# Skewing the patch-filter stage by one unit: reordered schedules on ScalarE, VectorE and TensorE

A Trainium2 kernel in raw Bass, reviewed for correctness before it was run.

## The reference

~~~python
import numpy as np
import jax
import jax.numpy as jnp
def _softmax(x, axis=-1):
    return jax.nn.softmax(x, axis=axis)
def _gelu(x):
    return jax.nn.gelu(x, approximate=True)
def _silu(x):
    return jax.nn.silu(x)
def _sigmoid(x):
    return jax.nn.sigmoid(x)
def _layernorm(x, axis=-1, eps=1e-5):
    m = jnp.mean(x, axis=axis, keepdims=True)
    v = jnp.var(x, axis=axis, keepdims=True)
    return (x - m) / jnp.sqrt(v + eps)
def _scatter_add(tgt, idx, src, axis=0):
    return tgt.at[idx].add(src)
def _segment_sum(src, seg, n):
    return jax.ops.segment_sum(src, seg, n)
kernel_name = 'mk_conv_preact_d1_conv_nchw64_92bac9'
def setup_inputs(seed: int = 0):
    np.random.seed(seed)
    _w = jnp.asarray
    def _rec_inputs():
        import jax
        import jax.numpy as jnp
        _gk = jax.random.key(seed)
        x = -0.000125 + 0.9999 * jax.random.normal(jax.random.fold_in(_gk, 1), (8, 64, 256, 256), jnp.float32)
        return x
    x = _rec_inputs()
    def _L0_conv_setup():
        import jax, jax.numpy as jnp
        import numpy as np
        P = 4
        key = jax.random.key(seed)
        k = jax.random.split(key, 6)
        B, C, H, W, HID = (8, 64, 256, 256, 256)
        return {'x': jax.random.normal(k[0], (B, C, H, W), dtype=jnp.float32), 'w1': jax.random.normal(k[1], (HID, C), dtype=jnp.float32) * 0.05, 'b1': jax.random.normal(k[2], (HID,), dtype=jnp.float32) * 0.05, 'w2': jax.random.normal(k[3], (C, HID), dtype=jnp.float32) * 0.05, 'b2': jax.random.normal(k[4], (C,), dtype=jnp.float32) * 0.05, 'cweight': jax.random.normal(k[5], (P, P // 2 + 1, C, 2), dtype=jnp.float32)}
    _L0_conv_all = _L0_conv_setup()
    _L0_conv_in = {k: v for k, v in _L0_conv_all.items() if k in ('w1', 'b1', 'w2', 'b2', 'cweight', )}
    del _L0_conv_all
    return {
        "x": x,
        "L0_conv_w1": _L0_conv_in["w1"],
        "L0_conv_b1": _L0_conv_in["b1"],
        "L0_conv_w2": _L0_conv_in["w2"],
        "L0_conv_b2": _L0_conv_in["b2"],
        "L0_conv_cweight": _L0_conv_in["cweight"],
    }
def reference(x, L0_conv_w1, L0_conv_b1, L0_conv_w2, L0_conv_b2, L0_conv_cweight):
    import jax
    import jax.numpy as jnp
    def _L0_conv_ref(x, w1, b1, w2, b2, cweight):
        import jax, jax.numpy as jnp
        import numpy as np
        P = 4
        h = jnp.einsum('bchw,oc->bohw', x, w1) + b1[None, :, None, None]
        h = jax.nn.gelu(h, approximate=False)
        y = jnp.einsum('bchw,oc->bohw', h, w2) + b2[None, :, None, None]
        b, c, H, W = y.shape
        y = y.reshape(b, c, H // P, P, W // P, P).transpose(0, 2, 4, 3, 5, 1)
        yf = jnp.fft.rfft2(y.astype(jnp.float32), axes=(3, 4), norm='ortho')
        w = cweight[..., 0] + 1j * cweight[..., 1]
        yf = yf * w
        y = jnp.fft.irfft2(yf, s=(P, P), axes=(3, 4), norm='ortho')
        y = y.transpose(0, 5, 1, 3, 2, 4).reshape(b, c, H, W)
        return y.astype(x.dtype)
    def _gn(v, G=32, eps=1e-5):
        B_, C_, H_, W_ = v.shape
        g = v.reshape(B_, G, C_ // G, H_, W_)
        m = jnp.mean(g, axis=(2, 3, 4), keepdims=True)
        s = jnp.var(g, axis=(2, 3, 4), keepdims=True)
        return ((g - m) / jnp.sqrt(s + eps)).reshape(v.shape)
    def _ln_c(v, eps=1e-6):
        m = jnp.mean(v, axis=1, keepdims=True)
        s = jnp.var(v, axis=1, keepdims=True)
        return (v - m) / jnp.sqrt(s + eps)
    def _ln_t(v, eps=1e-5):
        m = jnp.mean(v, axis=-1, keepdims=True)
        s = jnp.var(v, axis=-1, keepdims=True)
        return (v - m) / jnp.sqrt(s + eps)
    def _to_tokens(v):
        B_, C_, H_, W_ = v.shape
        return v.reshape(B_, C_, H_ * W_).transpose(0, 2, 1)
    def _from_tokens(t, like):
        B_, C_, H_, W_ = like.shape
        return t.transpose(0, 2, 1).reshape(B_, C_, H_, W_)
    x = x + _L0_conv_ref(_gn(x), L0_conv_w1, L0_conv_b1, L0_conv_w2, L0_conv_b2, L0_conv_cweight)
    return x
_drawn_inputs = setup_inputs
def setup_inputs(seed=0):
    import zlib
    import numpy as np
    out = dict(_drawn_inputs(seed))
    spreads = {}
    factors = {}
    for name, (base, spread) in spreads.items():
        noise = np.random.default_rng([zlib.crc32(name.encode()), seed]).standard_normal(out[name].shape)
        drawn = base * np.exp(spread * noise) if base else spread * noise
        out[name] = jnp.asarray(drawn.astype(out[name].dtype))
    for name, factor in factors.items():
        out[name] = (out[name] * factor).astype(out[name].dtype)
    return out
~~~

## The kernel before

This version passed the check below.

~~~python
from contextlib import ExitStack
import numpy as np
import concourse.bass as bass
from concourse import mybir
F32 = mybir.dt.float32
F32R = mybir.dt.float32r
ALU = mybir.AluOpType
ACT = mybir.ActivationFunctionType
B, C, H, W, HID = 8, 64, 256, 256, 256
PATCH = 4
GROUPS = 32
EPS = 1e-5
P = 128
KH = HID // P
NI = 2
ROWS = 2 * PATCH
UW = ROWS // NI * W
CW = UW // 2
UNITS = H // ROWS
PAIRS = UNITS // 2
RING = UNITS + 4
NQ = 2 * (W // PATCH)
STAT = 6
CONSTS = 7
TAPS = 16
def filter_tables():
    table = np.zeros((NI, 24, 2 * TAPS))
    r = np.arange(PATCH)
    for u in range(PATCH):
        for v in range(PATCH // 2 + 1):
            for z in range(2):
                angle = 2 * np.pi * (u * r[:, None] + v * r[None, :]) / PATCH
                taps = (np.cos(angle) if z == 0 else -np.sin(angle)) / PATCH**2
                if v == 1:
                    taps = 2 * taps
                for n in range(TAPS):
                    al, be, t, to = (n >> 3) & 1, (n >> 2) & 1, (n >> 1) & 1, n & 1
                    for i in range(NI):
                        for other in range(2):
                            io = i ^ other
                            d, e = (io - i) & 1, (to - t) & 1
                            sign = (-1) ** (al * (io < i) + be * (to < t))
                            k = sum((-1) ** (al * a + be * s) * taps[d + 2 * a, e + 2 * s]
                                    for a in range(2) for s in range(2))
                            table[i, u * 6 + v * 2 + z, other * TAPS + n] = sign * k / 4
    return np.round(table * 64) / 64
def program(nc, x, w1t, b1t, w2t, b2t, cwt, table, masks, out):
    ctx = ExitStack()
    with ctx:
        def sb(name, shape, dt=F32):
            return ctx.enter_context(nc.sbuf_tensor(name, shape, dt))
        def ps(name, shape):
            return ctx.enter_context(nc.psum_tensor(name, shape, F32))
        def sem(name):
            return ctx.enter_context(nc.semaphore(name))
        ring = sb("ring", [P, RING, UW])
        xcut = sb("xcut", [P, 2, NI, CW], F32R)
        hid = sb("hid", [P, 2, KH, NI, CW])
        ycopy = sb("ycopy", [P, 2 * W])
        eo = sb("eo", [P, 2, UW // 2])
        vin = sb("vin", [P, 2, 2, 2, NQ])
        zcopy = sb("zcopy", [P, UW // 2])
        gj = sb("gj", [P, 2, 2, 2, NQ])
        conv = sb("conv", [P, UW])
        taps = sb("taps", [P, TAPS, P])
        w1 = sb("w1", [P, HID])
        w1s = sb("w1s", [P, HID])
        w1hi = sb("w1hi", [P, HID], F32R)
        w1lo = sb("w1lo", [P, HID], F32R)
        w2 = sb("w2", [P, KH, C])
        b1 = sb("b1", [P, KH])
        b2 = sb("b2", [P, 1])
        cw = sb("cw", [24, C])
        tab = sb("tab", [24, NI, 2 * TAPS])
        mask = sb("mask", [P, 2, P])
        diag = sb("diag", [P, 2 * TAPS])
        stats = sb("stats", [P, UNITS, 2 * STAT])
        mv = sb("mv", [P, 2])
        part = sb("part", [P, 1])
        swapped = sb("swapped", [P, 1])
        rows = sb("rows", [P, 1])
        buddy = sb("buddy", [P, 1])
        mean = sb("mean", [P, 1])
        nmean = sb("nmean", [P, 1])
        var = sb("var", [P, 1])
        rstd = sb("rstd", [P, 1])
        nhalf = sb("nhalf", [P, 1])
        hps = ps("hps", [P, KH, NI, CW])
        yps = ps("yps", [P, 2, CW])
        zps = ps("zps", [P, 2, 2, 2, NQ])
        consts_in = sem("consts_in")
        x_in = [sem("x_in0"), sem("x_in1")]
        x_out = [sem("x_out0"), sem("x_out1")]
        diag_ready = sem("diag_ready")
        diag_copied = sem("diag_copied")
        taps_made = sem("taps_made")
        staged = sem("staged")
        scaled = sem("scaled")
        mm1_done = sem("mm1_done")
        gelu_done = sem("gelu_done")
        mm2_done = sem("mm2_done")
        ycopied = sem("ycopied")
        y_read = sem("y_read")
        v_ready = sem("v_ready")
        z_ready = sem("z_ready")
        zcopied = sem("zcopied")
        z_read = sem("z_read")
        conv_ready = sem("conv_ready")
        added = sem("added")
        xhi_done = sem("xhi_done")
        nmean_ready = sem("nmean_ready")
        var_ready = sem("var_ready")
        rstd_ready = sem("rstd_ready")
        x_v = x.rearrange("n c (u r i) w -> n u i c r w", r=ROWS // NI, i=NI)
        out_v = out.rearrange("n c (u r i) w -> n u i c r w", r=ROWS // NI, i=NI)
        block = ctx.enter_context(nc.Block())
        @block.sync
        def _(sp):
            def place(pair, k):
                values = (pair // PAIRS, 2 * (pair % PAIRS) + k, (2 * pair + k) % RING)
                return [v if isinstance(v, int) else sp.snap(v) for v in values]
            def rows_of_ring(slot, i):
                return ring[i * C:(i + 1) * C, bass.ds(slot, 1), :].rearrange("c o (r w) -> c (o r) w", w=W)
            def load(n, u, slot, k):
                for i in range(NI):
                    sp.dma_start(rows_of_ring(slot, i), x_v[n, u, i]).then_inc(x_in[k], 16)
            def store_half(n, u, slot, k, i):
                sp.dma_start(out_v[n, u, i], rows_of_ring(slot, i)).then_inc(x_out[k], 16)
            for k in range(2):
                load(*place(0, k), k)
            for dst, src in ((w1, w1t), (w2, w2t), (b1, b1t), (b2, b2t), (cw, cwt), (tab, table), (mask, masks)):
                sp.dma_start(dst[:], src).then_inc(consts_in, 16)
            with sp.Fori(1, RING // 2) as pair:
                for k in range(2):
                    there = place(pair, k)
                    sp.wait_ge(x_in[k], 32 * pair)
                    load(*there, k)
            with sp.Fori(0, B * PAIRS - RING // 2) as pair:
                for k in range(2):
                    done, following = place(pair, k), place(pair + RING // 2, k)
                    sp.wait_ge(added, 2 * pair + k + 2)
                    store_half(*done, k, 0)
                    sp.wait_ge(x_in[k], 32 * pair + 32 * (RING // 2))
                    store_half(*done, k, 1)
                    sp.wait_ge(x_out[k], 32 * pair + 32)
                    load(*following, k)
            with sp.Fori(B * PAIRS - RING // 2, B * PAIRS) as pair:
                places = [place(pair, k) for k in range(2)]
                for k in range(2):
                    sp.wait_ge(added, 2 * pair + k + 2)
                    store_half(*places[k], k, 0)
                    sp.wait_ge(x_out[1 - k], 32 * pair + 32 * k)
                    store_half(*places[k], k, 1)
            for k in range(2):
                sp.wait_ge(x_out[k], 32 * B * PAIRS)
        @block.gpsimd
        def _(pool):
            def rstd_of_image(n):
                pool.wait_ge(var_ready, n + 1)
                nc.gpsimd.tensor_tensor(rstd[:], var[:], nhalf[:], ALU.pow).then_inc(rstd_ready, 1)
            def add_unit(g):
                slot = ring[:, bass.ds(g % RING, 1), :].rearrange("p o (b j w) -> p (o b) j w", b=2, j=2)
                pool.wait_ge(conv_ready, g + 1)
                nc.gpsimd.tensor_tensor(slot, slot, conv[:].rearrange("p (j b w) -> p b j w", j=2, b=2),
                                        ALU.add).then_inc(added, 1)
            pool.sem_inc(added, 1)
            rstd_of_image(0)
            with pool.Fori(0, UNITS - 2) as g:
                add_unit(g)
            rstd_of_image(1)
            with pool.Fori(1, B - 1) as n:
                with pool.Fori(0, UNITS) as u:
                    add_unit(UNITS * n + u - 2)
                rstd_of_image(n + 1)
            with pool.Fori(UNITS * (B - 1) - 2, UNITS * B) as g:
                add_unit(g)
        @block.scalar
        def _(act):
            def gelu(c, par):
                for k in range(KH):
                    act.wait_ge(mm1_done, KH * c + k + 1)
                    nc.scalar.activation(hid[:, par, k], hps[:, k], ACT.Gelu,
                                         bias=b1[:, k:k + 1]).then_inc(gelu_done, 1)
            def copy_y(g):
                act.wait_ge(mm2_done, 2 * g + 2)
                nc.scalar.activation(ycopy[:].rearrange("p (b w) -> p b w", b=2), yps[:, :, W:2 * W],
                                     ACT.Identity, bias=b2[:, 0:1]).then_inc(ycopied, 1)
            def copy_z(g):
                act.wait_ge(z_ready, g + 1)
                nc.scalar.copy(zcopy[:], zps[:, 1].rearrange("p a b q -> p (a b q)")).then_inc(zcopied, 1)
            def stage_hi(g, par):
                slot = ring[:, bass.ds(g % RING, 1), par * CW:(par + 1) * CW].rearrange("p o f -> p (o f)")
                for i in range(NI):
                    rows = slice(i * C, (i + 1) * C)
                    last = nc.scalar.activation(xcut[rows, par, i], slot[rows], ACT.Identity, bias=nmean[rows, 0:1])
                last.then_inc(xhi_done, 1)
            act.wait_ge(consts_in, 16 * CONSTS)
            act.wait_ge(nmean_ready, 1)
            for par in range(2):
                stage_hi(0, par)
            gelu(0, 0)
            stage_hi(1, 0)
            gelu(1, 1)
            stage_hi(1, 1)
            gelu(2, 0)
            copy_y(0)
            stage_hi(2, 0)
            with act.Fori(1, UNITS * B - 2) as g:
                gelu(2 * g + 1, 1)
                stage_hi(g + 1, 1)
                copy_z(g - 1)
                gelu(2 * g + 2, 0)
                copy_y(g)
                act.wait_ge(nmean_ready, (g + 2) // UNITS + 1)
                stage_hi(g + 2, 0)
            last = UNITS * B - 1
            gelu(2 * last - 1, 1)
            stage_hi(last, 1)
            copy_z(last - 2)
            gelu(2 * last, 0)
            copy_y(last - 1)
            gelu(2 * last + 1, 1)
            copy_z(last - 1)
            copy_y(last)
            copy_z(last)
        @block.vector
        def _(dve):
            V = nc.vector
            def make_taps():
                dve.wait_ge(consts_in, 16 * CONSTS)
                dve.wait_ge(diag_ready, 1)
                V.tensor_copy(diag[:], zps[:, 0, 0, 0, 0:2 * TAPS]).then_inc(diag_copied, 1)
                dve.wait_ge(diag_copied, 1)
                for n in range(TAPS):
                    same = V.tensor_scalar(taps[:, n], mask[:, 0], diag[:, n:n + 1], None, ALU.mult)
                same.then_inc(taps_made, 1)
                dve.wait_ge(taps_made, 1)
                for n in range(TAPS):
                    other = V.scalar_tensor_tensor(taps[:, n], mask[:, 1], diag[:, TAPS + n:TAPS + n + 1],
                                                   taps[:, n], ALU.mult, ALU.add)
                other.then_inc(taps_made, 1)
            def statistics(pair, v, k):
                dve.wait_ge(x_in[k], 32 * pair + 32)
                for h in range(2):
                    V.bn_stats(stats[:, bass.ds(2 * v + k, 1), h * STAT:(h + 1) * STAT],
                                      ring[:, bass.ds((2 * pair + k) % RING, 1), h * CW:(h + 1) * CW])
            def then(ins):
                dve.drain()
            def moments(n):
                def group_sum():
                    V.tensor_copy(swapped[0:C], part[C:P])
                    then(V.tensor_copy(swapped[C:P], part[0:C]))
                    then(V.tensor_tensor(rows[:], part[:], swapped[:], ALU.add))
                    then(V.stream_shuffle(buddy[:], rows[:], [m ^ 1 for m in range(32)]))
                    then(V.tensor_tensor(rows[:], rows[:], buddy[:], ALU.add))
                dve.drain()
                then(V.bn_aggr(mv[:], stats[:].rearrange("p u s -> p (u s)")))
                then(V.tensor_copy(part[:], mv[:, 0:1]))
                group_sum()
                then(V.tensor_scalar(mean[:], rows[:], 0.25, None, ALU.mult))
                then(V.tensor_tensor(part[:], mv[:, 0:1], mean[:], ALU.subtract))
                then(V.scalar_tensor_tensor(part[:], part[:], part[:], mv[:, 1:2], ALU.mult, ALU.add))
                group_sum()
                V.tensor_scalar(nmean[:], mean[:], -1.0, None, ALU.mult).then_inc(nmean_ready, 1)
                V.tensor_scalar(var[:], rows[:], 0.25, EPS, ALU.mult, ALU.add).then_inc(var_ready, 1)
            def scale_w1(n):
                dve.wait_ge(rstd_ready, n + 1)
                then(V.tensor_scalar(w1s[:], w1[:], rstd[:], None, ALU.mult))
                if not (isinstance(n, int) and n == 0):
                    dve.wait_ge(mm1_done, 2 * KH * UNITS * n)
                then(V.tensor_copy(w1hi[:], w1s[:]))
                V.tensor_tensor(w1lo[:], w1s[:], w1hi[:].bitcast(F32), ALU.subtract).then_inc(scaled, 1)
            def rows_of(g, par):
                return ring[:, bass.ds(g % RING, 1), par * CW:(par + 1) * CW].rearrange("p o f -> p (o f)")
            def stage_lo(g, par):
                dve.wait_ge(xhi_done, 2 * g + par + 1)
                for i in range(NI):
                    rows, others = slice(i * C, (i + 1) * C), slice((1 - i) * C, (2 - i) * C)
                    last = V.scalar_tensor_tensor(xcut[others, par, i], rows_of(g, par)[rows], nmean[rows],
                                                  xcut[rows, par, i].bitcast(F32), ALU.add, ALU.subtract)
                last.then_inc(staged, 1)
            def sums_over_j(g):
                dve.wait_ge(ycopied, g + 1)
                for alpha, op in enumerate((ALU.add, ALU.subtract)):
                    last = V.scalar_tensor_tensor(eo[:, alpha].rearrange("p (b w) -> p b w", b=2), yps[:, :, 0:W],
                                                  b2[:, 0:1], ycopy[:].rearrange("p (b w) -> p b w", b=2),
                                                  ALU.add, op)
                last.then_inc(y_read, 1)
            def sums_over_s(g):
                dve.wait_ge(y_read, g + 1)
                e = eo[:].rearrange("p a (q s t) -> p s a t q", s=2, t=2)
                V.tensor_tensor(vin[:, 0], e[:, 0], e[:, 1], ALU.add)
                V.tensor_tensor(vin[:, 1], e[:, 0], e[:, 1], ALU.subtract).then_inc(v_ready, 1)
            def back_over_alpha(g):
                dve.wait_ge(zcopied, g + 1)
                z1 = zcopy[:].rearrange("p (a b q) -> p a b q", a=2, b=2)
                V.tensor_tensor(gj[:, 0], zps[:, 0], z1, ALU.add)
                V.tensor_tensor(gj[:, 1], zps[:, 0], z1, ALU.subtract).then_inc(z_read, 1)
            def back_over_beta(g):
                dve.wait_ge(z_read, g + 2)
                dve.wait_ge(added, g + 1)
                o = conv[:].rearrange("p (j q s t) -> p s j t q", j=2, s=2, t=2)
                V.tensor_tensor(o[:, 0], gj[:, :, 0], gj[:, :, 1], ALU.add)
                V.tensor_tensor(o[:, 1], gj[:, :, 0], gj[:, :, 1], ALU.subtract).then_inc(conv_ready, 1)
            def way_in(g):
                sums_over_j(g)
                sums_over_s(g)
            def way_back(g):
                back_over_alpha(g)
                back_over_beta(g)
            def unit(pair, k, v=None, staging=True):
                g = 2 * pair + k
                sums_over_j(g)
                sums_over_s(g)
                if staging:
                    stage_lo(g + 2, 0)
                if v is not None:
                    statistics(pair + PAIRS, v, k)
                if staging:
                    stage_lo(g + 2, 1)
                way_back(g)
            def last_pair(pair, n, following):
                g = 2 * pair
                if following:
                    for k in range(2):
                        statistics(pair + PAIRS, PAIRS - 1, k)
                    moments(n + 1)
                way_in(g)
                if following:
                    scale_w1(n + 1)
                    for par in range(2):
                        stage_lo(g + 2, par)
                way_back(g)
                unit(pair, 1, staging=following)
            dve.sem_inc(z_read, 1)
            V.memset(nhalf[:], -0.5)
            make_taps()
            with dve.Fori(0, PAIRS) as pair:
                for k in range(2):
                    statistics(pair, pair, k)
            moments(0)
            scale_w1(0)
            for g in range(2):
                for par in range(2):
                    stage_lo(g, par)
            with dve.Fori(0, PAIRS - 1) as v:
                for k in range(2):
                    unit(v, k, v)
            last_pair(PAIRS - 1, 0, True)
            with dve.Fori(1, B - 1) as n:
                with dve.Fori(0, PAIRS - 1) as v:
                    for k in range(2):
                        unit(PAIRS * n + v, k, v)
                last_pair(PAIRS * n + PAIRS - 1, n, True)
            with dve.Fori(0, PAIRS - 1) as v:
                for k in range(2):
                    unit(PAIRS * (B - 1) + v, k)
            last_pair(PAIRS * B - 1, B - 1, False)
        @block.tensor
        def _(pe):
            T = nc.tensor
            def mm1(c, par):
                pe.wait_ge(staged, c + 1)
                for k in range(KH):
                    if not (isinstance(c, int) and c == 0):
                        pe.wait_ge(gelu_done, KH * (c - 1) + k + 1)
                    for w in (w1hi, w1lo):
                        for i in range(NI):
                            last = T.matmul(hps[:, k, i], w[:, k * P:(k + 1) * P], xcut[:, par, i],
                                            start=w is w1hi, stop=w is w1lo)
                    last.then_inc(mm1_done, 1)
            def mm2(c, par):
                pe.wait_ge(gelu_done, KH * c + KH)
                for k in range(KH):
                    for i in range(NI):
                        last = T.matmul(yps[i * C:(i + 1) * C, par], w2[:, k], hid[:, par, k, i],
                                        start=k == 0, stop=k == KH - 1)
                last.then_inc(mm2_done, 1)
            def conv_matmuls(g):
                pe.wait_ge(v_ready, g + 1)
                pe.wait_ge(z_read, g + 1)
                for al in range(2):
                    for be in range(2):
                        for to in range(2):
                            for t in range(2):
                                last = T.matmul(zps[:, al, be, to], taps[:, al * 8 + be * 4 + t * 2 + to],
                                                vin[:, be, al, t], start=t == 0, stop=t == 1)
                last.then_inc(z_ready, 1)
            pe.wait_ge(consts_in, 16 * CONSTS)
            for i in range(NI):
                last = T.matmul(zps[i * C:(i + 1) * C, 0, 0, 0, 0:2 * TAPS], cw[:], tab[:, i], start=True, stop=True)
            last.then_inc(diag_ready, 1)
            pe.wait_ge(scaled, 1)
            mm1(0, 0)
            mm1(1, 1)
            mm2(0, 0)
            mm1(2, 0)
            mm2(1, 1)
            pe.wait_ge(taps_made, 2)
            with pe.Fori(1, UNITS * B - 1) as g:
                mm1(2 * g + 1, 1)
                pe.wait_ge(y_read, g)
                mm2(2 * g, 0)
                conv_matmuls(g - 1)
                pe.wait_ge(scaled, (g + 1) // UNITS + 1)
                mm1(2 * g + 2, 0)
                mm2(2 * g + 1, 1)
            last_unit = UNITS * B - 1
            mm1(2 * last_unit + 1, 1)
            pe.wait_ge(y_read, last_unit)
            mm2(2 * last_unit, 0)
            conv_matmuls(last_unit - 1)
            mm2(2 * last_unit + 1, 1)
            conv_matmuls(last_unit)
def kernel(x, L0_conv_w1, L0_conv_b1, L0_conv_w2, L0_conv_b2, L0_conv_cweight):
    import concourse.bacc as bacc
    from concourse.bass_utils import run_bass_kernel_spmd
    w1t = np.asarray(L0_conv_w1).T
    eye = np.eye(P, dtype=np.float32)
    arrays = {
        "x": np.asarray(x),
        "w1t": np.concatenate([w1t] * NI),
        "b1t": np.asarray(L0_conv_b1).reshape(KH, P).T,
        "w2t": np.asarray(L0_conv_w2).T.reshape(KH, P, C).transpose(1, 0, 2),
        "b2t": np.concatenate([np.asarray(L0_conv_b2)] * NI)[:, None],
        "cwt": np.asarray(L0_conv_cweight).transpose(0, 1, 3, 2).reshape(24, C),
        "table": filter_tables().transpose(1, 0, 2).astype(np.float32),
        "masks": np.stack([eye, np.roll(eye, C, axis=1)], axis=1),
    }
    arrays = {name: np.ascontiguousarray(a) for name, a in arrays.items()}
    nc = bacc.Bacc("TRN2", target_bir_lowering=False, num_devices=1)
    args = [nc.dram_tensor(name, a.shape, mybir.dt.from_np(a.dtype), kind="ExternalInput").ap()
            for name, a in arrays.items()]
    out = nc.dram_tensor("out", (B, C, H, W), F32, kind="ExternalOutput").ap()
    program(nc, *args, out)
    result = run_bass_kernel_spmd(nc, [arrays], core_ids=[0])
    return result.results[0]["out"]
~~~

## The change

The change takes the filter's round trip through PSUM off each unit's critical path. TensorE issues `conv_matmuls(g-1)` after both halves of `mm2`, ScalarE runs `copy_z(g-1)` at the end of its trip, and VectorE runs `way_back(g - 1)` inside unit g. In `unit`, the first half of the staging for unit g+2, `stage_lo(g + 2, 0)`, moves ahead of `sums_over_s`. Added waits on `z_ready` and `conv_ready` replace orderings that the old program order supplied, and the first and last units are peeled to fill and drain the pipeline.

~~~diff
--- before.py
+++ after.py
@@ -207,22 +207,22 @@
             stage_hi(2, 0)
             with act.Fori(1, UNITS * B - 2) as g:
                 gelu(2 * g + 1, 1)
                 stage_hi(g + 1, 1)
-                copy_z(g - 1)
                 gelu(2 * g + 2, 0)
                 copy_y(g)
                 act.wait_ge(nmean_ready, (g + 2) // UNITS + 1)
                 stage_hi(g + 2, 0)
+                copy_z(g - 1)
             last = UNITS * B - 1
             gelu(2 * last - 1, 1)
             stage_hi(last, 1)
-            copy_z(last - 2)
             gelu(2 * last, 0)
             copy_y(last - 1)
+            copy_z(last - 2)
             gelu(2 * last + 1, 1)
+            copy_y(last)
             copy_z(last - 1)
-            copy_y(last)
             copy_z(last)
         @block.vector
         def _(dve):
             V = nc.vector
@@ -287,8 +287,10 @@
                                                   ALU.add, op)
                 last.then_inc(y_read, 1)
             def sums_over_s(g):
                 dve.wait_ge(y_read, g + 1)
+                if not (isinstance(g, int) and g == 0):
+                    dve.wait_ge(z_ready, g)
                 e = eo[:].rearrange("p a (q s t) -> p s a t q", s=2, t=2)
                 V.tensor_tensor(vin[:, 0], e[:, 0], e[:, 1], ALU.add)
                 V.tensor_tensor(vin[:, 1], e[:, 0], e[:, 1], ALU.subtract).then_inc(v_ready, 1)
             def back_over_alpha(g):
@@ -307,19 +309,20 @@
                 sums_over_s(g)
             def way_back(g):
                 back_over_alpha(g)
                 back_over_beta(g)
-            def unit(pair, k, v=None, staging=True):
+            def unit(pair, k, v=None, staging=True, back=True):
                 g = 2 * pair + k
                 sums_over_j(g)
-                sums_over_s(g)
                 if staging:
                     stage_lo(g + 2, 0)
+                sums_over_s(g)
+                if back:
+                    way_back(g - 1)
                 if v is not None:
                     statistics(pair + PAIRS, v, k)
                 if staging:
                     stage_lo(g + 2, 1)
-                way_back(g)
             def last_pair(pair, n, following):
                 g = 2 * pair
                 if following:
                     for k in range(2):
@@ -329,9 +332,9 @@
                 if following:
                     scale_w1(n + 1)
                     for par in range(2):
                         stage_lo(g + 2, par)
-                way_back(g)
+                way_back(g - 1)
                 unit(pair, 1, staging=following)
             dve.sem_inc(z_read, 1)
             V.memset(nhalf[:], -0.5)
             make_taps()
@@ -342,9 +345,11 @@
             scale_w1(0)
             for g in range(2):
                 for par in range(2):
                     stage_lo(g, par)
-            with dve.Fori(0, PAIRS - 1) as v:
+            for k in range(2):
+                unit(0, k, 0, back=k == 1)
+            with dve.Fori(1, PAIRS - 1) as v:
                 for k in range(2):
                     unit(v, k, v)
             last_pair(PAIRS - 1, 0, True)
             with dve.Fori(1, B - 1) as n:
@@ -355,8 +360,10 @@
             with dve.Fori(0, PAIRS - 1) as v:
                 for k in range(2):
                     unit(PAIRS * (B - 1) + v, k)
             last_pair(PAIRS * B - 1, B - 1, False)
+            dve.wait_ge(conv_ready, UNITS * B - 1)
+            way_back(UNITS * B - 1)
         @block.tensor
         def _(pe):
             T = nc.tensor
             def mm1(c, par):
@@ -400,18 +407,18 @@
             with pe.Fori(1, UNITS * B - 1) as g:
                 mm1(2 * g + 1, 1)
                 pe.wait_ge(y_read, g)
                 mm2(2 * g, 0)
-                conv_matmuls(g - 1)
                 pe.wait_ge(scaled, (g + 1) // UNITS + 1)
                 mm1(2 * g + 2, 0)
                 mm2(2 * g + 1, 1)
+                conv_matmuls(g - 1)
             last_unit = UNITS * B - 1
             mm1(2 * last_unit + 1, 1)
             pe.wait_ge(y_read, last_unit)
             mm2(2 * last_unit, 0)
+            mm2(2 * last_unit + 1, 1)
             conv_matmuls(last_unit - 1)
-            mm2(2 * last_unit + 1, 1)
             conv_matmuls(last_unit)
 def kernel(x, L0_conv_w1, L0_conv_b1, L0_conv_w2, L0_conv_b2, L0_conv_cweight):
     import concourse.bacc as bacc
     from concourse.bass_utils import run_bass_kernel_spmd
~~~

## The check

The check is the build for the chip, then a run in the instruction-level simulator with its race detector on. The run must end, and the outputs must be finite and agree with the reference within bounds. The ways it can end:

A. it passes
B. a data race: two accesses to the same memory (SBUF, PSUM or DRAM) that nothing orders, a PSUM bank conflict among them
C. a semaphore race: a wait that different increments can meet, or an increment or clear that is not ordered with a wait and can change what the wait sees
D. deadlock or hang: instructions wait on each other for ever, whether the build finds the cycle, the simulator stops, or the run times out
E. NaN or inf turns up in an output or on the way
F. wrong values: finite, but they differ from the reference by more than the check allows
G. a read of memory that was never written or still holds another tile's data, or an access out of bounds
H. the build refuses the kernel: no space, an operand or instruction that the hardware rules do not allow, or a check of the builder such as low-precision accumulation
I. the chip stops the program with an error

## The review, before the run

**`vin`.** `sums_over_s(g)` writes it and `conv_matmuls(g-1)` reads it. The old `way_back(g-1)` no longer stands between them, but `dve.wait_ge(z_ready, g)` does. `conv_matmuls(g-1)` raises `z_ready` to g, so the write follows the read. Safe.

**`zps`, `zcopy`.** `z_read` starts at 1 and equals g+2 after `back_over_alpha(g)`. `conv_matmuls(g)` waits for g+1, so it follows the reads of unit g-1. `copy_z(g)` waits for `z_ready` g+1, so it cannot overwrite `zcopy` early. ScalarE reads bank 1 and VectorE reads bank 0 only after `zcopied`. No bank conflict.

**`yps`, `ycopy`, `hid`, `hps`, `xcut`.** The relative order of `mm1`, `mm2`, `gelu`, `copy_y` and `stage_hi` is kept. `mm2(2g)` still waits for `y_read` g. `stage_hi(g+2, 0)` still follows `gelu(2g+2)`. Safe.

**`eo`, `gj` on VectorE alone.** From unit 1 on, the `z_read` wait in `back_over_beta(g-1)` covers `sums_over_s(g)` before `sums_over_j(g+1)` rewrites `eo`. Only between units 0 and 1 (`back=False`) does the write-after-read rest on the in-order queue, with two `bn_stats` and two staging operations between. `gj` is covered by the `y_read` wait in the next `sums_over_s`, and at the end by `dve.wait_ge(conv_ready, UNITS * B - 1)`. The peeled start is a small doubt for the race detector.

**Steady state, unit g.**
- `sums_over_j(g)` needs `mm2(2g+1)`, which now precedes `conv_matmuls(g-1)`.
- `stage_lo(g+2, 0)` needs `stage_hi(g+2, 0)`, which precedes `copy_z(g-1)`.
- `conv_matmuls(g-1)` needs `v_ready` g and `z_read` g, both produced in unit g-1.

No cycle inside an ordinary unit. The ring has 36 slots; statistics of unit g+32 need the store of unit g-4, which is long added.

**Image boundary, the least trusted place.** GpSimd's program is unchanged: `rstd_of_image(0)`, then `with pool.Fori(0, UNITS - 2) as g: add_unit(g)`, then `rstd_of_image(1)`. The loop covers units 0 to 29. `add_unit(29)` executes `pool.wait_ge(conv_ready, g + 1)`, that is `conv_ready` ≥ 30. Only after that does GpSimd reach the second `rstd_ready` increment.

`conv_ready` rises only in `back_over_beta`:
- Unit 0 runs with `back=False` and adds nothing.
- Units 1 to 29 run `way_back(0)` to `way_back(28)`, giving 29 increments.
- `last_pair(PAIRS - 1, 0, True)` has g = 30. It does statistics, `moments(1)` and `way_in(30)`, then `scale_w1(1)`.
- `scale_w1(1)` begins with `dve.wait_ge(rstd_ready, n + 1)`, that is `rstd_ready` ≥ 2.
- `way_back(g - 1)`, which is `way_back(29)`, stands after `scale_w1`.

So VectorE waits for `rstd_ready` = 2 with `conv_ready` at 29. GpSimd waits for `conv_ready` = 30 before it can compute that `rstd`. Neither can move.

Before the change unit 29 ended with `way_back(29)`, so `conv_ready` was already 30 and the GpSimd trip count fitted. The skew lowers the count by one, but neither the bound `UNITS - 2` nor the place of `way_back(g - 1)` in `last_pair` was adapted.

The other engines do not break the cycle. TensorE passes `conv_matmuls(29)`: `v_ready` is 30, and `z_read` is 1 + 29 = 30. It then runs `mm1(63)` and stops in trip 31 at `pe.wait_ge(scaled, ...)` for 2. ScalarE stops at `gelu(64, 0)`, waiting for `mm1_done`. SP stops waiting for `added`. None of them increments `conv_ready` or `rstd_ready`.

`way_in(30)` itself completes, so the stop is exactly at `scale_w1(1)`, at the end of the first image.

**Numerics, shapes, build.** No operand, layout, dtype or allocation changes. The new waits are ordinary.

Chances: A 2%, B 6%, C 2%, D 87%, E 0.5%, F 1%, G 0.5%, H 0.5%, I 0.5%.

Forecast: D

## The result

The version failed with a data race.

~~~text
RaceCondition: Single-core race (core 0)
WRITE(eo) without proper synchronization with prior op READ(eo) which is DVE instruction #132, but this WRITE is only synchronized with DVE instructions through #130.
Prior Instruction I-758 : DVE TensorTensor out=[dt.float32@vin_set+512:[[1024, 128], [1, 512]]] in=[dt.float32@eo_set:[[1024, 128], [512, 2], [1, 2], [4, 128]], dt.float32@eo_set+2:[[1024, 128], [512, 2], [1, 2], [4, 128]]] op=AluOpType.subtract  update:S[v_ready]++1
Current Instruction I-766 : DVE TensorScalarPtr wait:S[ycopied]>=2 out=[dt.float32@eo_set:[[1024, 128], [1, 512]]] in=[dt.float32@yps_set:[[1024, 128], [512, 2], [1, 256]], dt.float32@b2_set:[[1, 128], [1, 1]], dt.float32@ycopy_set:[[512, 128], [1, 512]]] op0=AluOpType.add reverse0=False op1=AluOpType.add reverse1=False apply_transpose=False is_tensor_scalar_addr=False is_scalar_tensor_tensor=True is_tensor_tensor_scan=False negate_second_output=False 
~~~

## The repair

A later version passed the same check. Against the failing version:

~~~diff
--- before.py
+++ after.py
@@ -22,6 +22,7 @@
 NQ = 2 * (W // PATCH)
 STAT = 6
 CONSTS = 7
+LAG = 3
 TAPS = 16
 def filter_tables():
     table = np.zeros((NI, 24, 2 * TAPS))
@@ -165,14 +166,14 @@
                                         ALU.add).then_inc(added, 1)
             pool.sem_inc(added, 1)
             rstd_of_image(0)
-            with pool.Fori(0, UNITS - 2) as g:
+            with pool.Fori(0, UNITS - LAG) as g:
                 add_unit(g)
             rstd_of_image(1)
             with pool.Fori(1, B - 1) as n:
                 with pool.Fori(0, UNITS) as u:
-                    add_unit(UNITS * n + u - 2)
+                    add_unit(UNITS * n + u - LAG)
                 rstd_of_image(n + 1)
-            with pool.Fori(UNITS * (B - 1) - 2, UNITS * B) as g:
+            with pool.Fori(UNITS * (B - 1) - LAG, UNITS * B) as g:
                 add_unit(g)
         @block.scalar
         def _(act):
@@ -281,6 +282,8 @@
                 last.then_inc(staged, 1)
             def sums_over_j(g):
                 dve.wait_ge(ycopied, g + 1)
+                if not (isinstance(g, int) and g == 0):
+                    dve.wait_ge(v_ready, g)
                 for alpha, op in enumerate((ALU.add, ALU.subtract)):
                     last = V.scalar_tensor_tensor(eo[:, alpha].rearrange("p (b w) -> p b w", b=2), yps[:, :, 0:W],
                                                   b2[:, 0:1], ycopy[:].rearrange("p (b w) -> p b w", b=2),
@@ -295,6 +298,8 @@
                 V.tensor_tensor(vin[:, 1], e[:, 0], e[:, 1], ALU.subtract).then_inc(v_ready, 1)
             def back_over_alpha(g):
                 dve.wait_ge(zcopied, g + 1)
+                if not (isinstance(g, int) and g == 0):
+                    dve.wait_ge(conv_ready, g)
                 z1 = zcopy[:].rearrange("p (a b q) -> p a b q", a=2, b=2)
                 V.tensor_tensor(gj[:, 0], zps[:, 0], z1, ALU.add)
                 V.tensor_tensor(gj[:, 1], zps[:, 0], z1, ALU.subtract).then_inc(z_read, 1)
@@ -361,7 +366,6 @@
                 for k in range(2):
                     unit(PAIRS * (B - 1) + v, k)
             last_pair(PAIRS * B - 1, B - 1, False)
-            dve.wait_ge(conv_ready, UNITS * B - 1)
             way_back(UNITS * B - 1)
         @block.tensor
         def _(pe):
~~~

## Which parts matter

Each of these was run through the same check:

- the repair without its part at lines 364 to 364 (from `dve.wait_ge(conv_ready, UNITS * B - 1)`) of the failing version: passed the check
- only the part of the repair at lines 284 to 284 (from `for alpha, op in enumerate((ALU.add, ALU.subtract)):`) of the failing version: deadlocked ("DeadlockException: Deadlock detected! / simulate(): machine quiescent with 7 timeline(s) still parked — deadlock: /   core 0 I-1020: parked on SemWait { wait: SyncWait { sync_type: semaphore, id: 124, ant_name: Some("rstd_ready"), wait_mode: sem_ge_imm, wait_value: Some(2), wait_reg: None }, receive_overhead_ns: 7 }")
- the repair without its part at lines 168 to 168 (from `with pool.Fori(0, UNITS - 2) as g:`) of the failing version: deadlocked ("DeadlockException: Deadlock detected! / simulate(): machine quiescent with 7 timeline(s) still parked — deadlock: /   core 0 I-1024: parked on SemWait { wait: SyncWait { sync_type: semaphore, id: 124, ant_name: Some("rstd_ready"), wait_mode: sem_ge_imm, wait_value: Some(2), wait_reg: None }, receive_overhead_ns: 7 }")
- the repair without its part at lines 173 to 175 (from `add_unit(UNITS * n + u - 2)`) of the failing version: deadlocked ("DeadlockException: Deadlock detected! / simulate(): machine quiescent with 10 timeline(s) still parked — deadlock: /   core 0 I-1061: parked on SemWait { wait: SyncWait { sync_type: semaphore, id: 120, ant_name: Some("added"), wait_mode: sem_ge_imm, wait_value: Some(31), wait_reg: None }, receive_overhead_ns: 7 }")
- the repair without its part at lines 298 to 298 (from `z1 = zcopy[:].rearrange("p (a b q) -> p a b q", a=2, b=2)`) of the failing version: failed with a data race ("RaceCondition: Single-core race (core 0) / WRITE(gj) without proper synchronization with prior op READ(gj) which is DVE instruction #3774, but this WRITE is only synchronized with DVE instructions through #3772. / Prior Instruction I-1622 : DVE TensorTensor out=[dt.float32@conv_set+2:[[1024, 128], [512, 2], [1, 2], [4, 128]]] in=[dt.float32@gj_set:[[1024, 128], [512, 2], [1, 256]], dt.float32@gj_set+256:[[1024, 128], [512, 2], [1, 256]]] op=AluOpType.subtract  update:S[conv_ready]++1")
- only the part of the repair at lines 25 to 25 (from `TAPS = 16`) of the failing version: failed with a data race, as before

## Why

The fault that stops the run is the reuse of `eo` between units 0 and 1 on VectorE. `sums_over_s(0)` reads `eo`, and `sums_over_j(1)` overwrites it. Both run on VectorE, and in the failing version no semaphore wait or drain orders that write after that read.

The numbers in the message can be counted out, leaving drains and semaphore operations aside:
- `memset` and `make_taps`: 34 instructions.
- The first statistics: 64.
- `moments(0)`: 17.
- `scale_w1(0)`: 3.
- The first staging: 8.

That makes 126. In unit 0, `sums_over_j(0)` is #127 and #128, `stage_lo(2, 0)` is #129 and #130, and `sums_over_s(0)` is #131 and #132. #132 is the subtraction that updates `v_ready`, as printed.

The write waits for `ycopied` ≥ 2:
- The second `ycopied` increment comes from `copy_y(1)`, which waits for `mm2(3, 1)`.
- TensorE runs `mm2(3, 1)` after `mm1(4, 0)`.
- `mm1(4, 0)` waits for `staged` ≥ 5, which the last instruction of `stage_lo(2, 0)` raises.

So the write is ordered behind #130 and no further.

The version before the change had several orderings here. `stage_lo(g + 2, 0)` stood after `sums_over_s(g)`, so the same chain covered the read. `way_back(0)` closed unit 0 and waited for `zcopied`, which depends on `v_ready`. TensorE ran `conv_matmuls(0)`, which waits for `v_ready`, before `mm2(3, 1)`, and ScalarE ran `copy_z(0)` before `copy_y(1)`. The change moves the staging up, peels unit 0 with `back=False` and moves `conv_matmuls` and `copy_z` later, so all of them are lost. From unit 1 on, `back_over_beta(g-1)` waits for a `z_read` increment issued after `sums_over_s(g)`, which covers the read.

The repair's wait `dve.wait_ge(v_ready, g)` in `sums_over_j` removes the race by a real ordering: `v_ready` reaches g only when `sums_over_s(g-1)` is complete. Run alone, this part no longer raced but deadlocked on `rstd_ready` ≥ 2.

That is a second, independent fault, which the run had not yet reached. On VectorE, `scale_w1(n + 1)` stands before `way_back(g - 1)` in `last_pair`. On GpSimd, the loop over units 0 to 29 stands before `rstd_of_image(1)`. VectorE waits for `rstd_ready` = 2 with `conv_ready` at 29, while GpSimd waits for `conv_ready` = 30.

`UNITS - LAG` ends the loop at unit 28, which needs only 29. Leaving that part out deadlocks again on `rstd_ready` ≥ 2. Leaving out the other two GpSimd bounds skips unit 29: `added` stays at 30, `back_over_beta(30)` needs 31, and `add_unit(30)` needs `conv_ready` 31. That run stopped on `added` ≥ 31. `LAG = 3` alone only defines the number.

The wait `dve.wait_ge(conv_ready, g)` in `back_over_alpha` is unrelated to the `eo` race. The repair deletes the final `dve.wait_ge(conv_ready, UNITS * B - 1)`, and the new wait takes its place. Without it the check reported `gj`. By the same count #3774 is the last instruction of `back_over_beta(254)`, so the unordered write is `back_over_alpha(255)` at the tail. Keeping the old final wait beside the new one passed, so its deletion is only tidying.

Not run: the `v_ready` wait with the three `LAG` bounds and the old final wait kept, without the new `back_over_alpha` wait. The `v_ready` wait on unit 1 alone was not run either.

## On a chip

Nothing shown proves harm from this race: the Trainium skill (VectorE: DVE Perf Modes) measures stale same-engine reads after writes, not a write that follows a read, and says the next operation does not start until the pipeline empties, except that one which is not held starts earlier; four Vector instructions stand between here. The checker demands an explicit ordering all the same. The deadlock behind it rests on the code's semaphore counts and would stop a chip too.

## The review in hindsight

The review found the exact place and then let it go: "Only between units 0 and 1 (`back=False`) does the write-after-read rest on the in-order queue, with two `bn_stats` and two staging operations between." It called this "a small doubt for the race detector" and gave B 6%.

Two things were left unchecked. The first was whether queue order satisfies the detector. The code suggested not: VectorE waits on its own increments with `dve.wait_ge(y_read, g + 1)` and `dve.wait_ge(taps_made, 1)`, and calls `dve.drain()` between dependent operations. The change itself adds `dve.wait_ge(conv_ready, UNITS * B - 1)`, which guards the same kind of hazard on `gj`. Following `ycopied` ≥ 2 back would have ended at `staged` ≥ 5, which now stands before the read.

The second was which fault comes first. The unguarded write is in unit 1, while the deadlock needs unit 30.

The deadlock analysis was right. With the `eo` wait alone, the run stopped on `rstd_ready` ≥ 2, as the review had worked out. Its account of `gj` also holds: the final wait guarded the tail, and with that wait deleted and nothing in its place the check reported `gj`.

## What to carry to other kernels

When a stage is skewed or peeled, list every buffer that one engine reads and later overwrites, and name the semaphore or drain that orders the two in each peeled trip; here the detector did not accept VectorE's queue order alone as ordering a write behind an earlier read. Moving a block that signals ahead of a read can remove an ordering that nobody wrote down. Recount every other engine's loop bounds against the new lag, and when two faults are found, place both in run order before saying which shows first.
